# A change to a kernel

A Trainium2 kernel in raw Bass. Each change is traced through the code before it is run; then its result is given, and at the end why.

## The inputs

From the reference program:

~~~python
kernel_name = 'mk_perceiver_d1_seqx_r8_0be8db'
~~~

The reference program's inputs, by name, type and shape:

~~~text
x: float32 [1, 64, 512]
ctx_4096: float32 [1, 6272, 512]
L0_xattn_Wq: float32 [512, 4096]
L0_xattn_bq: float32 [4096]
L0_xattn_Wkv: float32 [512, 2048]
L0_xattn_bkv: float32 [2048]
L0_xattn_Wo: float32 [4096, 512]
L0_xattn_bo: float32 [512]
L0_attn_codes_attn: int32 [4, 512, 512]
L0_attn_scales_attn: float32 [4, 512, 8]
L0_attn_codes_gu: int32 [2, 1792, 512]
L0_attn_scales_gu: float32 [2, 1792, 8]
L0_attn_codes_down: int32 [512, 1792]
L0_attn_scales_down: float32 [512, 28]
L0_attn_lora_A_h: float32 [6, 16, 512]
L0_attn_lora_A_down: float32 [16, 1792]
L0_attn_lora_B_attn: float32 [4, 512, 16]
L0_attn_lora_B_gu: float32 [2, 1792, 16]
L0_attn_lora_B_down: float32 [512, 16]
L0_ffn_W_base: float32 [512, 512]
L0_ffn_b_base: float32 [512]
L0_ffn_enc0: float32 [32, 512]
L0_ffn_enc1: float32 [8, 512]
L0_ffn_coefs0: float32 [3, 512, 32]
L0_ffn_coefs1: float32 [3, 512, 8]
L0_ffn_mask0: bool [3, 512, 32]
L0_ffn_mask1: bool [3, 512, 8]
~~~

## The kernel

This version passes the check below. Parts that the changes do not touch are left out, as marked.

~~~python
from contextlib import ExitStack
import numpy as np
import concourse.bass as bass
from concourse import mybir
ALU = mybir.AluOpType
ACT = mybir.ActivationFunctionType
AX_X = mybir.AxisListType.X
F32 = mybir.dt.float32
F32R = mybir.dt.float32r
I32 = mybir.dt.int32
U16 = mybir.dt.uint16
U8 = mybir.dt.uint8
BF16 = mybir.dt.bfloat16
P = 128
HID = 512
KT = HID // P
TOK = 64
KEYS = 6272
D = 128
NKV = 8
G = 4
NH = NKV * G
ROWS = G * TOK
RT = ROWS // P
CT = 7
CHUNK = CT * P
NCH = KEYS // CHUNK
HALF = CHUNK // 2
SCALE = float(1.0 / np.sqrt(D))
FFN = 1792
FT = FFN // P
RANK = 16
R0, R1, NEXP = 32, 8, 3
RR = R0 + R1
QBLK = 64
# ... lines 36 to 39 left out
TW = 512
def lines_above():
    return [(NF4[p + 1] - NF4[p], NF4[p] - (NF4[p + 1] - NF4[p]) * p) for p in (8, 10, 12, 14)]
def lines_below():
    slopes = [NF4[p] - NF4[p + 1] for p in (0, 2, 4)] + [(NF4[5] - NF4[7]) / 2.0]
    return [(a, -NF4[p] - a * p) for a, p in zip(slopes, (0, 2, 4, 6))]
LINES = lines_above() + lines_below()
ATT_TILES = 4 * KT
GU_COLS = 2 * FFN // TW
GU_TILES = KT * GU_COLS
NT = ATT_TILES + GU_TILES + FT
EXTRA = NT - NCH * NKV
PIECE = CHUNK // 4
PIECES = KT * (CHUNK // PIECE)
PT_TILES = 4
PLACES = 5
FIRST_WQ_PIECE = 5
def ctx_piece(s, pair, place):
    if s > 0:
        piece = PLACES * pair + place
    elif pair == 0:
        piece = (0, 1, PIECES, PIECES, 2)[place]
    else:
        piece = PLACES * pair + place - 2
    return piece if piece < PIECES and s < NCH - 1 else None
EPS = 1e-5
HIGHEST = 3.0e38
def split_matmuls(nc, out, hi, lo, rhi, rlo, start=True, stop=True):
    nc.tensor.matmul(out, hi, rhi, start=start, stop=False)
    nc.tensor.matmul(out, hi, rlo, start=False, stop=False)
    return nc.tensor.matmul(out, lo, rhi, start=False, stop=stop)
def wait_apart(eng, sem, value, passed):
    eng.wait_ge(sem, value)
    eng.sem_inc(passed, 1)
def perceiver_block(nc, x, ctx_t, wq, bq, wkv, bk, bv, wo, bo, codes, scales, lora_a, lora_a_down, lora_b,
                    lora_b_down, w_base, b_base, enc, coefs, mask, fourier, ident_in, out):
    with ExitStack() as top:
        def sem(name):
            return top.enter_context(nc.semaphore(name))
        where = {}
        def sb(stack, name, shape, dt):
            handle = stack.enter_context(nc.sbuf_tensor(name, shape, dt))
            where[name] = nc.sbuf_base - 4 * int(np.prod(shape[1:]))
            return handle
        def psum(stack, name, shape):
            return stack.enter_context(nc.psum_tensor(name, shape, F32))
        weights = nc.dram_tensor("expanded_weights", [NT - EXTRA, P, TW], F32).ap()
        ident = sb(top, "ident", [P, P], F32)
        acc = sb(top, "acc", [P, NKV, RT, D], F32)
        denom = sb(top, "denom", [P, NKV, RT], F32)
        mins = sb(top, "mins", [P, NKV, RT, 4], F32)
        bv_sb = sb(top, "bv_sb", [P, NKV], F32)
        phase1 = ExitStack()
        wkv_hi = sb(phase1, "wkv_hi", [P, KT, 2 * NKV * D], F32R)
        wkv_lo = sb(phase1, "wkv_lo", [P, KT, 2 * NKV * D], F32R)
        q_hi = sb(phase1, "q_hi", [P, NKV, ROWS], F32R)
        q_lo = sb(phase1, "q_lo", [P, NKV, ROWS], F32R)
        bk_sb = sb(phase1, "bk_sb", [P, NKV], F32)
        ctx_st = sb(phase1, "ctx_st", [P, PIECE], F32)
        even_hi = sb(phase1, "ctx_even_hi", [P, KT, CHUNK], F32R)
        even_lo = sb(phase1, "ctx_even_lo", [P, KT, CHUNK], F32R)
        whole(nc, ctx_t, x, wq, bq, wkv, bk, bv, codes, scales, weights, wo, bo, lora_a, lora_a_down, lora_b, lora_b_down,
              w_base, b_base, enc, coefs, mask, fourier, ident_in, out, ident, acc, denom, mins, bk_sb, bv_sb, wkv_hi,
              wkv_lo, q_hi, q_lo, ctx_st, even_hi, even_lo, where, sem, sb, psum)
        phase1.close()
def whole(nc, ctx_t, x, wq, bq, wkv, bk, bv, codes, scales, weights, wo, bo, lora_a, lora_a_down, lora_b, lora_b_down,
          w_base, b_base, enc, coefs, mask, fourier, ident_in, out, ident, acc, denom, mins, bk_sb, bv_sb, wkv_hi,
          wkv_lo, q_hi, q_lo, ctx_st, even_hi, even_lo, where, sem, sb, psum):
    with ExitStack() as st:
        ctx_hi = [even_hi, sb(st, "ctx_odd_hi", [P, KT, CHUNK], F32R)]
        ctx_lo = [even_lo, sb(st, "ctx_odd_lo", [P, KT, CHUNK], F32R)]
        v_hi = sb(st, "v_hi", [P, CT, 2 * D], F32R)
        v_lo = sb(st, "v_lo", [P, CT, 2 * D], F32R)
        k_hi = sb(st, "k_hi", [P, CHUNK], F32R)
        k_lo = sb(st, "k_lo", [P, CHUNK], F32R)
        probs = sb(st, "probs", [P, RT, CHUNK], F32)
        pt_hi = sb(st, "pt_hi", [P, PT_TILES, ROWS], F32R)
        pt_lo = sb(st, "pt_lo", [P, PT_TILES, ROWS], F32R)
        probs_r = sb(st, "probs_r", [P, RT, CHUNK], F32R)
        ident_r = sb(st, "ident_r", [P, P], F32R)
        o_t = sb(st, "o_t", [P, ROWS], F32)
        small = sb(st, "drop_and_offsets", [P, RT + 4], F32)
        drop, offsets = small[:, 0:RT], small[:, RT:RT + 4]
        alpha = sb(st, "alpha", [P, 4, RT], F32)
        rowsum = sb(st, "rowsum", [P, 4, RT], F32)
        scale = sb(st, "scale", [P, TW], F32)
        code = sb(st, "code", [P, TW], I32)
        code16 = sb(st, "code16", [P, TW], BF16)
        slots = sb(st, "slots", [P, 6, TW], F32)
        p_kv = psum(st, "p_kv", [P, 2, 512])
        p_s = psum(st, "p_s", [P, 2, 512])
# ... lines 131 to 146 left out
        NB = NCH * NKV
        ACT_LINES = ((2, 2), (5, 5), (1, 1), (4, 4))
        SPLIT_TILE = 4
        def value_tiles(i):
            if i in (0, NB - 2):
                return range(CT)
            if i in (1, NB - 1):
                return range(0)
            return range(SPLIT_TILE) if i % 2 == 0 else range(SPLIT_TILE, CT)
# ... lines 156 to 166 left out
        def v_use(s, h, t):
            return kv_number["v", (NKV * s + h) // 2, t]
        def k_use(s, h, c):
            return kv_number["k", NKV * s + h, c]
        LAST_KV = v_use(NCH - 1, NKV - 2, CT - 1)
        def v_bank(i, t):
            if i == NB - 2 and t >= SPLIT_TILE:
                return 1 - t % 2
            return t % 2
        LATE_QUERY = 6
        def query_place(h):
            return p_o[:, 0:TW // 2] if h < LATE_QUERY else p_ot[:, 0:TW // 2]
        def k_place(h, c):
            return p_s[:, 0, 0:HALF] if c == 0 else p_kv[:, h % 2, 0:HALF]
        def s_place(h, c, r):
            return p_s[:, r, 0:HALF] if c == 0 else p_kv[:, r if h % 2 == 0 else 1 - r, 0:HALF]
        RING_ODD = 6
        WB = RING_ODD + 4 * (NKV // 2)
        WO_SLOTS = NH // 2
        SLOTS = (NH + NT - EXTRA) // 2 + KT // 2
        ITEMS = SLOTS + KT // 2
        GU_FIRST = ATT_TILES
        GU_PAIRS = GU_COLS // 2
        GU_STEPS = GU_PAIRS + 1
        LAST = GU_COLS - 1
        UPPER = slice(TOK, 2 * TOK)
        LOWER = slice(0, TOK)
        FOUR = range(WO_SLOTS + 3 * KT // 2, WO_SLOTS + 3 * KT // 2 + KT // 2)
        AHEAD = ((0, 3), (3, 6), (6, 9), (9, 12), (12, 14), (14, 16), (16, 18), (18, 22))
        SUMMED = range(WO_SLOTS, WO_SLOTS + 3 * KT // 2)
        LAST_I = NB - 1
        def over(name, shape, place, skip=0):
            return nc.alloc_sbuf_tensor_at(name, shape, F32, offset=where[place] + skip)
        wkv_raw = over("wkv_raw", [P, KT, 2 * NKV * D], "wkv_lo")
        ctx_raw = over("ctx_raw", [P, KT, CHUNK], "ctx_even_lo")
        wq_sb = [over(f"wq_{name}", [P, KT, TW], f"ctx_odd_{name}", 5 * CHUNK) for name in ("hi", "lo")]
        bq_sb = over("bq_sb", [P, NH], "ctx_odd_lo", 5 * CHUNK + 4 * KT * TW)
        xt = over("xt", [P, KT, TOK], "acc", 4 * 4 * ROWS)
        q_f = over("q_f", [P, ROWS], "acc", 5 * 4 * ROWS)
        q_part = over("q_part", [P, TW // 2], "acc", 6 * 4 * ROWS)
        x_in_sb = over("x_in_sb", [TOK, HID], "probs")
        xhat = over("xhat0", [TOK, HID], "probs", 4 * HID)
        stats0 = over("stats0", [TOK, 6], "probs", 8 * HID)
        mv0 = over("mv0", [TOK, 4], "probs", 8 * HID + 32)
        co = over("co", [P, KT, NEXP, RR], "ctx_odd_hi", RING_ODD * 2 * TW * 4)
        cm = over("cm", [P, KT, NEXP, RR], "ctx_odd_hi", RING_ODD * 2 * TW * 4 + 4 * TW)
        ws = over("ws", [P, KT, RR], "ctx_odd_hi", RING_ODD * 2 * TW * 4)
        mk = nc.alloc_sbuf_tensor_at("mk", [P, KT, NEXP, RR], U8, offset=where["ctx_st"] + 384)
        ring_odd = over("ring_odd", [P, RING_ODD, 2, TW], "ctx_odd_hi")
        extra = over("extra_tiles", [P, EXTRA, TW], "ctx_odd_hi", RING_ODD * 2 * TW * 4)
        ring_hi = over("ring_hi", [P, KT, 2 * NKV * D], "wkv_hi")
        ring_lo = over("ring_lo", [P, KT, 2 * NKV * D], "wkv_lo")
        def place_in_turn(place, tensors):
            got, skip = [], 0
            for name, shape in tensors:
                got.append(over(name, shape, place, skip))
                skip += -(-4 * int(np.prod(shape[1:])) // 32) * 32
            return got
        row = [P, TW // 2]
        turned_rows = [P, KT, TOK]
        ot, qkv_sum, x_sb, bo_sb, x_bo, la, lb_qkv, lb_o, e_o = place_in_turn("ctx_even_hi", (
# ... lines 228 to 234 left out
        y, y_xa, xb, sums, res, at, yt = place_in_turn("v_hi", (
            ("y", row), ("y_xa", row), ("xb", row), ("sums", row), ("res", row),
            ("at", turned_rows), ("yt", turned_rows)))
# ... lines 238 to 245 left out
        WO_BANK, TURN_BANK, RANK_BANK, QKV_BANK, DOWN_BANK = 2, 3, 4, 5, 7
        GU_BANKS = (5, 6, 2)
# ... lines 248 to 258 left out
        wkv_in = [sem(f"wkv_in{w}") for w in range(NKV + 1)]
# ... lines 260 to 263 left out
        HALF_COLS = [slice(i * TW // 2, (i + 1) * TW // 2) for i in range(2)]
        HALVES = (LOWER, UPPER)
# ... lines 266 to 272 left out
        late = [(lb_d[32 * i:32 * i + RANK, :], lora_b_down) for i in range(4)]
        late += [(bb_sb[HALVES[i], :], b_base[HALF_COLS[i]].partition_broadcast(TOK)) for i in range(2)]
        names = {}
        def tile_quarters(n):
            m = n % WB
            if m < RING_ODD:
                return ring_odd[:, m].rearrange("p t (b c) -> p (t b) c", b=2)
            pair, which = divmod(m - RING_ODD, 4)
            slab = ring_hi if which % 2 == 0 else ring_lo
            first = (which // 2 * NKV + 2 * pair) * D
            return slab[:, :, first:first + 2 * D]
        def last_use(m):
            if m < RING_ODD:
                return v_use(NCH - 2, NKV - 2, CT - 1)
            pair, which = divmod(m - RING_ODD, 4)
            if which < 2:
                return k_use(NCH - 1, 2 * pair, 1)
            return v_use(NCH - 1, 2 * pair, CT - 1)
        def tile_of(n, j):
            return tile_quarters(n)[:, 2 * j:2 * j + 2]
        def as_quarters(bank):
            return bank.rearrange("p (b c) -> p b c", b=2)
        def tile_number(n, j):
            tile = 2 * n - NH - (KT if n > FOUR[-1] else 0)
            pair, k = divmod((tile - GU_FIRST) // 2, KT)
            if tile >= GU_FIRST and pair < GU_PAIRS:
                return GU_FIRST + 2 * KT * pair + KT * j + k
            return tile + j
        def tile_source(n, j):
            if n < WO_SLOTS:
                return wo[2 * n + j]
            if n in FOUR:
                return fourier[:, 2 * (n - FOUR[0]) + j]
            if n >= SLOTS:
                return w_base[:, 2 * (n - SLOTS) + j]
            return weights[tile_number(n, j)]
        SECOND_KEY = NKV
        def wkv_piece(slab, w):
            if w == 0 or w == SECOND_KEY:
                return slab[:, :, (w // NKV) * D:(w // NKV + 1) * D]
            first = (w % 2 * NKV + w // 2 * 2) * D
            return slab[:, :, first:first + 2 * D]
        def wkv_turn(w):
            return 2 if w == SECOND_KEY else w if w < 2 else w + 1
        FIRST_PARTS = ((0, 0, 1), (0, 1, 1), (1, 0, 2), (2, 0, 1), (2, 1, 1), (3, 0, 1), (3, 1, 1))
        FIRST_DONE = ((1, 2), (3, 3), (4, 5), (6, 7))
        def place_of(k):
            return 2 * (k % 2) + k // 2
        TURNS = ("z", "a", "y", "z2")
        def step(name):
            if name not in names:
                names[name] = sem(name)
            return names[name]
        block = st.enter_context(nc.Block())
        @block.sync
        def _(sp):
            def load_ctx(s, piece, first=False):
                if not first:
                    sp.wait_ge(ctx_split, PIECES * (s - 1) + piece)
                k, q = piece // 4, piece % 4
                sp.dma_start(ctx_st[:], ctx_t[s, k, :, q * PIECE:(q + 1) * PIECE]).then_inc(ctx_in, 16)
            def codes_of(n, first=False):
                if not first:
                    sp.wait_ge(code_narrow, n)
                sp.dma_start(code[:], codes[n]).then_inc(code_in, 16)
            def scales_of(n, first=False):
                if not first:
                    sp.wait_ge(scaled, n)
                for b in range(2):
                    sp.dma_start(scale[b * QBLK:(b + 1) * QBLK, :],
                                 scales[n, b].partition_broadcast(QBLK)).then_inc(scale_in, 16)
            def load_slot(n):
                if n >= WB:
                    old = n - WB
                    if old in SUMMED:
                        sp.wait_ge(step("qkv_summed"), max(1, old - SUMMED[0] - KT + 1))
                    else:
                        sp.wait_ge(w_used, old + 1 if old < SUMMED[0] else old + 1 - len(SUMMED))
                if WO_SLOTS <= n < SLOTS and n not in FOUR:
                    sp.wait_ge(weight_out, 16 * (tile_number(n, 1) + 1))
                for j in range(2):
                    sp.dma_start(tile_of(n, j), as_quarters(tile_source(n, j))).then_inc(w_in[n % WB], 16)
            def tile_out(n):
                sp.wait_ge(scaled, n + 1)
                sp.dma_start(weights[n], slots[:, 3, :]).then_inc(weight_out, 16)
            def move_probs(i):
                if i > 0:
                    sp.wait_ge(pt_psum, 4 * i)
                for r in range(RT):
                    sp.wait_ge(exp_ready, 2 * i + 1 + r)
                    sp.dma_start(probs_r[:, r].bitcast(F32), probs[:, r]).then_inc(probs_moved, 16)
            def ring_slots(h):
                first, end = AHEAD[h]
                sp.wait_ge(kv_psum, max(last_use(m) for m in range(first, end)) + 1)
                for n in range(first, end):
                    load_slot(n)
            def load_wq(h):
                if h >= 2:
                    sp.wait_ge(q_psum, h - 1)
                sp.dma_start(wq_sb[h % 2][:], wq[:, :, h * TW:(h + 1) * TW]).then_inc(wq_in[h % 2], 16)
            def load_wkv(w):
                sp.dma_start(wkv_piece(wkv_raw, w), wkv_piece(wkv, w)).then_inc(wkv_in[w], 16)
            sp.dma_start(x_in_sb[:], x).then_inc(x_in, 16)
            sp.dma_start(ctx_raw[:, 0], ctx_t[0, 0]).then_inc(first_in[0], 16)
            sp.dma_start(ident[:], ident_in).then_inc(ident_in_sb, 16)
            sp.dma_start(ctx_raw[:, 2], ctx_t[0, 2]).then_inc(first_in[2], 16)
            load_wq(0)
            load_wkv(1)
            load_wq(1)
            codes_of(0, True)
            scales_of(0, True)
# ... lines 384 to 387 left out
            def chunk(s, last):
                for pair in range(NKV // 2):
                    n = NKV * s + 2 * pair
                    start = n == 0
                    def load(place):
                        piece = ctx_piece(s, pair, place)
                        if piece is not None:
                            load_ctx(s + 1, piece, start and piece == 0)
# ... lines 396 to 469 left out
        def _(pool):
            def split_ctx(s, piece, half):
                n, k = PIECES * (s - 1) + piece, piece // 4
                keys = slice(piece % 4 * PIECE, (piece % 4 + 1) * PIECE)
                wait_apart(pool, ctx_rounded, n + 1, pool_passed)
                nc.gpsimd.tensor_tensor(ctx_lo[half][:, k, keys], ctx_st[:], ctx_hi[half][:, k, keys].bitcast(F32),
                                        ALU.subtract).then_inc(ctx_split, 1)
            def narrow(n, first=False):
                wait_apart(pool, code_in, 16 * (n + 1), pool_passed)
                if not first:
                    wait_apart(pool, act_lines, 4 * n, pool_passed)
                    wait_apart(pool, pool_lines, 4 * n, pool_passed)
                nc.gpsimd.tensor_copy(code16[:], code[:]).then_inc(code_narrow, 1)
            def line(j, slot):
                nc.gpsimd.tensor_scalar(slots[:, slot, :], code16[:], LINES[j][0], LINES[j][1], ALU.mult,
                                        ALU.add).then_inc(pool_lines, 1)
            def first_lines(n, first=False):
                wait_apart(pool, code_narrow, n + 1, pool_passed)
                if not first:
                    wait_apart(pool, scaled, n, pool_passed)
                line(0, 0)
                if not first:
                    wait_apart(pool, weight_out, 16 * min(n, NB), pool_passed)
                line(3, 3)
            def last_lines(n):
                wait_apart(pool, merged, 6 * n + 2, pool_passed)
                line(7, 1)
                line(6, 3)
            def join(n):
# ... lines 499 to 507 left out
                place = slots[:, 3, :] if n < NB else extra[:, n - NB, :]
                nc.gpsimd.tensor_tensor(place, slots[:, 0, :], scale[:], ALU.mult).then_inc(scaled, 1)
            def sum_coefs():
                wait_apart(pool, coef_in, 32, pool_passed)
                nc.gpsimd.tensor_copy(cm[:], mk[:]).then_inc(masked, 1)
                wait_apart(pool, masked, 1, pool_passed)
                nc.gpsimd.tensor_tensor(cm[:], cm[:], co[:], ALU.mult).then_inc(masked, 1)
                wait_apart(pool, masked, 2, pool_passed)
                nc.gpsimd.tensor_tensor(ws[:], cm[:, :, 0, :], cm[:, :, 1, :], ALU.add).then_inc(masked, 1)
                wait_apart(pool, masked, 3, pool_passed)
                nc.gpsimd.tensor_tensor(ws[:], ws[:], cm[:, :, 2, :], ALU.add).then_inc(summed, 1)
            def add_rowsum(i, h):
                wait_apart(pool, alpha_ready, i + 1, pool_passed)
                nc.gpsimd.tensor_tensor(denom[:, h, :], denom[:, h, :], alpha[:, h % 4, :], ALU.mult).then_inc(
                    denom_scaled, 1)
                wait_apart(pool, denom_scaled, i + 1, pool_passed)
                wait_apart(pool, exp_ready, 2 * i + 2, pool_passed)
                nc.gpsimd.tensor_tensor(denom[:, h, :], denom[:, h, :], rowsum[:, h % 4, :], ALU.add).then_inc(
                    denom_summed, 1)
            for k, (j, _) in enumerate(ACT_LINES):
# ... lines 528 to 532 left out
            for dst, src in ((bq_sb, bq), (bk_sb, bk), (bv_sb, bv)):
                pool.dma_start(dst[:], src).then_inc(vecs_in, 16)
            pool.dma_start(ident_r[:], ident_in).then_inc(ident_r_in, 16)
            narrow(0, True)
            first_lines(0, True)
            def chunk(s, par, last):
                for pair in range(NKV // 2):
                    n = NKV * s + 2 * pair
                    def split(place):
                        piece = ctx_piece(s, pair, place)
                        if piece is not None:
                            split_ctx(s + 1, piece, 1 - par)
# ... lines 545 to 587 left out
                               scales[NB + 1, b].partition_broadcast(QBLK)).then_inc(step("last_scale_in"), 16)
            first_lines(NB + 1)
            last_lines(NB + 1)
            join(NB + 1)
        @block.tensor
        def _(pe):
            def project_keys(place, half, h, c, k):
                cols = slice(h * D, (h + 1) * D)
                keys = slice(c * HALF, (c + 1) * HALF)
                m = split_matmuls(nc, place, wkv_hi[:, k, cols], wkv_lo[:, k, cols],
                                  ctx_hi[half][:, k, keys], ctx_lo[half][:, k, keys],
                                  start=(k == 0), stop=(k == KT - 1))
                if k == KT - 1:
                    m.then_inc(kv_psum, 1)
            def turn_output(i):
                pe.wait_ge(o_out, i + 1)
                if i == 0:
                    pe.wait_ge(q_biased, NKV)
                else:
                    pe.wait_ge(ot_added, i)
                for r in range(RT):
                    m = nc.tensor.transpose(p_ot[:, r * D:(r + 1) * D], o_t[:, r * P:(r + 1) * P], ident[:])
                m.then_inc(ot_psum, 1)
# ... lines 611 to 626 left out
            def query_product(h):
                pe.wait_ge(wq_in[h % 2], 16 * (h // 2 + 1))
                if h >= LATE_QUERY:
                    pe.wait_ge(q_biased, h)
                elif h >= 1:
                    pe.wait_ge(q_out, h)
                for k in range(KT):
                    for i in range(2):
                        m = nc.tensor.matmul(query_place(h)[HALVES[i], :], xt[:, k], wq_sb[h % 2][:, k, HALF_COLS[i]],
                                             start=(k == 0), stop=(k == KT - 1))
                m.then_inc(q_psum, 1)
            def query_turn(h):
                pe.wait_ge(q_out, h + 1)
                if h >= 1:
                    pe.wait_ge(q_biased, h)
                for k in range(2):
                    m = nc.tensor.transpose(p_ot[:, ROWS + k * P:ROWS + (k + 1) * P], q_part[:, k * D:(k + 1) * D], ident[:])
                m.then_inc(q_turned, 1)
            def scores(i, h):
                if i < NKV:
                    pe.wait_ge(q_split, h + 1)
                for c in range(2):
                    use = kv_number["k", i - 1, c]
                    pe.wait_ge(kv_split, (LAST_KV if i == NB - 1 and c == 1 else use) + 1)
                    for r in range(RT):
                        m = split_matmuls(nc, s_place(h, c, r), q_hi[:, h, r * P:(r + 1) * P],
                                          q_lo[:, h, r * P:(r + 1) * P], k_hi[:, c * HALF:(c + 1) * HALF],
                                          k_lo[:, c * HALF:(c + 1) * HALF])
                        m.then_inc(scores_psum, 1)
            def value_tile(i, h, half, t):
                use = kv_number["v", i // 2, t]
                pe.wait_ge(scores_out, 4 * i + 4)
                pe.wait_ge(kv_split, use - 1)
                pair = h // 2 * 2
                cols = slice((NKV + pair) * D, (NKV + pair + 2) * D)
                for k in range(KT):
                    keys = slice(t * P, (t + 1) * P)
                    m = split_matmuls(nc, p_kv[:, v_bank(i, t), 0:2 * D], ctx_hi[half][:, k, keys],
                                      ctx_lo[half][:, k, keys], wkv_hi[:, k, cols], wkv_lo[:, k, cols],
                                      start=(k == 0), stop=(k == KT - 1))
                m.then_inc(kv_psum, 1)
            def weigh_values(i, first, last):
                if first == 0 and i > 0:
                    pe.wait_ge(o_out, i)
                pe.wait_ge(pt_split, 4 * i + (2 if last <= PT_TILES else 4))
                pe.wait_ge(kv_split, kv_number["v", i // 2, last - 1] + 1)
                d = slice((i % 2) * D, (i % 2 + 1) * D)
                for t in range(first, last):
                    m = split_matmuls(nc, p_o[:, 0:ROWS], v_hi[:, t, d], v_lo[:, t, d], pt_hi[:, t % PT_TILES],
                                      pt_lo[:, t % PT_TILES], start=(t == 0), stop=(t == CT - 1))
                if last == CT:
                    m.then_inc(o_psum, 1)
            used = [0]
            def next_slot():
                n = used[0]
                used[0] += 1
                pe.wait_ge(w_in[n % WB], 32 * (n // WB + 1))
                return n
            def stream(bank, lhs, first, last=False):
                n = next_slot()
                for j in range(2):
                    for i in range(2):
                        m = nc.tensor.matmul(bank[HALVES[i], 0:TW // 2], lhs[j], tile_of(n, j)[:, i],
                                             start=(first and j == 0), stop=(last and j == 1))
                m.then_inc(w_used, 1)
            def stream_apart(bank, lhs, first):
                n = next_slot()
                for j in range(2):
                    m = nc.tensor.matmul(as_quarters(bank[HALVES[j], :]), lhs, tile_of(n, j), start=first, stop=False)
                m.then_inc(w_used, 1)
            def turn(src, dst):
                for k in range(2):
                    m = nc.tensor.transpose(dst[:, k * P:(k + 1) * P], src[:, k * P:(k + 1) * P], ident[:])
                m.then_inc(step("turned"), 1)
            def mean_and_turn(n, src):
                pe.wait_ge(step("rows"), n + 1)
                nc.tensor.matmul(pb[RANK_BANK][:, 2 * P:2 * P + TOK], row_sums[:, n:n + 1].broadcast_to([P, P]),
                                 two_idents[:], start=True, stop=True).then_inc(step("mean_psum"), 1)
                turn(src, pb[TURN_BANK])
            def swap_moments(n):
                pe.wait_ge(step("moments"), n + 1)
                for i in range(2):
                    m = nc.tensor.matmul(pb[TURN_BANK][HALVES[i], 3 * P:3 * P + 6], ident[:, HALVES[1 - i]],
                                         stats[:, n, 0], start=True, stop=True)
                m.then_inc(step("swapped"), 1)
            def into_rank(dst, lhs, rhs, name):
                for k in range(len(lhs)):
                    m = nc.tensor.matmul(dst, lhs[k], rhs[k], start=(k == 0), stop=(k == len(lhs) - 1))
                m.then_inc(step(name), 1)
            wo_psum, qkv_psum, down_psum = pb[WO_BANK], pb[QKV_BANK], pb[DOWN_BANK]
            def turn_attention(h):
                pe.wait_ge(divided, h + 1)
                if h >= 2:
                    pe.wait_ge(attn_t, h - 1)
                for r in range(RT):
                    m = nc.tensor.transpose(pb[h % 2][:, r * P:(r + 1) * P], acc[:, h, r, :], ident[:])
                m.then_inc(attn_turned, 1)
            def add_low_rank(bank, lhs, rhs):
                for i in range(2):
                    m = nc.tensor.matmul(bank[HALVES[i], 0:TW // 2], lhs, rhs[:, HALF_COLS[i]], start=False, stop=True)
                return m
            def project_out(h, half=None):
                pe.wait_ge(attn_t, h + 1)
                for g in range(0, G, 2) if half is None else (2 * half,):
                    stream(wo_psum, [ot[:, h, (g + j) * TOK:(g + j + 1) * TOK] for j in range(2)], h + g == 0,
                           h == NKV - 1 and g == G - 2)
            def next_keys(i, h, half, c):
                nh, nhalf = (h + 1, half) if h + 1 < NKV else (0, 1 - half)
                if c == 0:
                    pe.wait_ge(scores_out, 4 * i + 1)
                else:
                    pe.wait_ge(scores_out, 4 * i + 4)
                    pe.wait_ge(kv_split, kv_number["k", i, 1] - 1)
                for k in range(KT):
                    project_keys(k_place(h, c), nhalf, nh, c, k)
            def first_block(h, half):
# ... lines 743 to 756 left out
                query_product(4)
                pe.wait_ge(wkv_split, wkv_turn(SECOND_KEY) + 1)
                next_keys(0, h, half, 0)
                query_turn(4)
# ... lines 761 to 850 left out
            def fold(k):
                slot = FOUR[k // 2]
                pe.wait_ge(w_in[slot % WB], 32 * (slot // WB + 1))
                for i in range(2):
                    m = nc.tensor.matmul(pb[DOWN_BANK][i * TOK:i * TOK + RR, 0:TW // 2], ws[:, k, :],
                                         tile_of(slot, k % 2)[:, i], start=(k == 0), stop=(k == KT - 1))
                return m
# ... lines 858 to 908 left out
            def turn_gated(c):
                pe.wait_ge(step("h_ready"), c + 1)
                if c >= 2:
                    pe.wait_ge(step("h_t"), c - 1)
                for j in range(2 if c < GU_PAIRS else 1):
                    m = nc.tensor.transpose(pb[c % 2][:, j * P:(j + 1) * P], gate[:, c % 2, 4, j * P:(j + 1) * P],
                                            ident[:])
                m.then_inc(step("h_turned"), 1)
# ... lines 917 to 947 left out
            def low_down(first, last):
                for t in range(first, last):
                    group = t % 4 * 32
                    m = nc.tensor.matmul(pb[RANK_BANK][group:group + RANK, 0:TOK], lad[:, t], ht[:, t], start=(t < 4),
                                         stop=(t >= FT - 4))
                return m
# ... lines 954 to 995 left out
        def _(act):
            def round_kv(use, dst, src, bias=None):
                act.wait_ge(kv_psum, use + 1)
                nc.scalar.activation(dst, src, ACT.Identity, bias=0.0 if bias is None else bias).then_inc(kv_rounded, 1)
            def round_keys(i, h, c):
                nh = (h + 1) % NKV
                round_kv(kv_number["k", i, c], k_hi[:, c * HALF:(c + 1) * HALF], k_place(h, c), bk_sb[:, nh:nh + 1])
            def round_values(i, t):
                round_kv(kv_number["v", i // 2, t], v_hi[:, t], p_kv[:, v_bank(i, t), 0:2 * D])
            def round_probs(i, c):
                act.wait_ge(pt_psum, 4 * i + c + 1)
                n, at = min(2, CT - 2 * c), 2 * c % PT_TILES
                nc.scalar.activation(pt_hi[:, at:at + n, :].rearrange("p t q -> p (t q)"),
                                     p_t[:, c % 2, 0:n * ROWS], ACT.Copy).then_inc(pt_rounded, 1)
            def output_out(i):
                act.wait_ge(o_psum, i + 1)
                if i == 1:
                    act.wait_ge(ot_psum, i)
                nc.scalar.activation(o_t[:], p_o[:, 0:ROWS], ACT.Copy).then_inc(o_out, 1)
            def round_ctx(s, h, par, place):
                piece = ctx_piece(s, h // 2, place)
                if piece is None:
                    return
                if s == 0 and piece == FIRST_WQ_PIECE:
                    act.wait_ge(q_split, NKV)
                act.wait_ge(ctx_in, 16 * (PIECES * s + piece + 1))
                keys = slice(piece % 4 * PIECE, (piece % 4 + 1) * PIECE)
                nc.scalar.activation(ctx_hi[1 - par][:, piece // 4, keys], ctx_st[:], ACT.Copy).then_inc(ctx_rounded, 1)
            def lines(n, first=0, last=4):
                act.wait_ge(code_narrow, n + 1)
                for k, (j, slot) in enumerate(ACT_LINES[first:last], first):
                    if n >= 1:
                        if k < 3:
                            act.wait_ge(merged, 6 * (n - 1) + 3 + k)
                        else:
                            act.wait_ge(joined, n)
                    nc.scalar.activation(slots[:, slot, :], code16[:], ACT.Identity, bias=offsets[:, k:k + 1],
                                         scale=LINES[j][0]).then_inc(act_lines, 1)
            def load_table(function, place):
                nc.scalar.activation(spare[:, place:place + 1], ident[:, 0:1], function)
            def root(n):
                act.wait_ge(step("variance"), n + 1)
                nc.scalar.activation(mv[:, n, 3:4], mv[:, n, 2:3], ACT.Sqrt).then_inc(step("deviation"), 1)
            def divide(h):
                act.wait_ge(inverted, h + 1)
                act.wait_ge(ot_added, (NCH - 1) * NKV + h + 1)
                for r in range(RT):
                    m = nc.scalar.activation(acc[:, h, r, :], acc[:, h, r, :], ACT.Copy, scale=denom[:, h, r:r + 1])
                m.then_inc(divided, 1)
            def query_out(h):
                act.wait_ge(q_psum, h + 1)
                if h >= 1:
                    act.wait_ge(q_turned, h)
                nc.scalar.activation(q_part[:], query_place(h), ACT.Copy).then_inc(q_out, 1)
            def round_first(k, c, n):
                act.wait_ge(first_in[k], 16)
                keys = slice(c * HALF, (c + n) * HALF)
                nc.scalar.activation(even_hi[:, k, keys], ctx_raw[:, k, keys], ACT.Copy).then_inc(first_rounded, 1)
            def round_wkv(w):
                act.wait_ge(wkv_in[w], 16)
                nc.scalar.activation(wkv_piece(wkv_hi, w), wkv_piece(wkv_raw, w), ACT.Copy).then_inc(wkv_rounded, 1)
            def weigh(i, h, half, r):
                now = 0 if half else 3
                if r == 0:
                    act.wait_ge(max_ready, i + 1)
                    nc.scalar.activation(alpha[:, h % 4, :], drop, ACT.Exp).then_inc(alpha_ready, 1)
                nc.scalar.activation(probs[:, r, :], probs[:, r, :], ACT.Exp, bias=mins[:, h, r, now:now + 1],
                                     scale=-1.0, accum_out=rowsum[:, h % 4, r:r + 1]).then_inc(exp_ready, 1)
# ... lines 1064 to 1131 left out
                round_probs(i - 1, 2)
                round_probs(i - 1, 3)
                divide(NKV - 3)
                output_out(i - 1)
                for c in range(2):
                    round_probs(i, c)
                divide(NKV - 2)
                for c in range(2, 4):
                    round_probs(i, c)
            act.dma_start(wkv_piece(wkv_raw, 0), wkv_piece(wkv, 0)).then_inc(wkv_in[0], 16)
            for k in (1, 3):
                act.dma_start(ctx_raw[:, k], ctx_t[0, k]).then_inc(first_in[k], 16)
            act.dma_start(wkv_piece(wkv_raw, SECOND_KEY), wkv_piece(wkv, SECOND_KEY)).then_inc(wkv_in[SECOND_KEY], 16)
            round_wkv(0)
            act.wait_ge(var_ready, 1)
            nc.scalar.activation(mv0[:, 3:4], mv0[:, 2:3], ACT.Sqrt).then_inc(std_ready, 1)
            for k, c, n in FIRST_PARTS:
                round_first(k, c, n)
            act.wait_ge(offsets_ready, 1)
            nc.scalar.activation(alpha[:, 3, 0:1], offsets[:, 0:1], ACT.Exp)
            act.wait_ge(vecs_in, 48)
            for c in range(2):
                round_keys(-1, NKV - 1, c)
# ... lines 1155 to 1167 left out
            root(0)
            act.wait_ge(w_used, WO_SLOTS + len(FOUR))
            nc.scalar.activation(w_four[:], pb[DOWN_BANK][:, 0:TW // 2], ACT.Copy, scale=0.5).then_inc(step("folded_out"), 1)
            load_table(ACT.Exp, 1)
            lines(NB + 1)
            for c in range(GU_STEPS):
                w = 2 * P if c < GU_PAIRS else P
                act.wait_ge(step("gu_psum"), c + 1)
                if c >= 2:
                    act.wait_ge(step("one_plus"), c - 1)
                nc.scalar.activation(gate[:, c % 2, 0, 0:w], pb[GU_BANKS[c % 3]][:, 0:w], ACT.Exp,
                                     scale=-1.0).then_inc(step("exp_gate"), 1)
            load_table(ACT.Sqrt, 2)
            root(1)
            act.wait_ge(step("final"), 1)
            act.dma_start(out[:, HALF_COLS[1]], res[UPPER, :]).then_inc(step("stored"), 16)
        @block.vector
        def _(dve):
            def split_kv(use, dst, src, hi, bias=None):
                dve.wait_ge(kv_rounded, use + 1)
                if bias is None:
                    nc.vector.tensor_tensor(dst, src, hi.bitcast(F32), ALU.subtract).then_inc(kv_split, 1)
                else:
                    nc.vector.scalar_tensor_tensor(dst, src, bias, hi.bitcast(F32), ALU.add,
                                                   ALU.subtract).then_inc(kv_split, 1)
            def split_keys(i, h, c):
                nh, keys = (h + 1) % NKV, slice(c * HALF, (c + 1) * HALF)
                split_kv(kv_number["k", i, c], k_lo[:, keys], k_place(h, c), k_hi[:, keys], bk_sb[:, nh:nh + 1])
            def split_values(i, t):
                split_kv(kv_number["v", i // 2, t], v_lo[:, t], p_kv[:, v_bank(i, t), 0:2 * D], v_hi[:, t])
            def split_probs(i, c):
                dve.wait_ge(pt_rounded, 4 * i + c + 1)
                n, at = min(2, CT - 2 * c), 2 * c % PT_TILES
                nc.vector.tensor_tensor(pt_lo[:, at:at + n, :].rearrange("p t q -> p (t q)"),
                                        p_t[:, c % 2, 0:n * ROWS],
                                        pt_hi[:, at:at + n, :].rearrange("p t q -> p (t q)").bitcast(F32),
                                        ALU.subtract).then_inc(pt_split, 1)
            def add_output(i, h):
                dve.wait_ge(alpha_ready, i + 1)
                dve.wait_ge(ot_psum, i + 1)
                par = h % 4
                for r in range(RT):
                    m = nc.vector.scalar_tensor_tensor(acc[:, h, r, :], acc[:, h, r, :], alpha[:, par, r:r + 1],
                                                       p_ot[:, r * D:(r + 1) * D], ALU.mult, ALU.add)
                m.then_inc(ot_added, 1)
            def score_stats(i, h, half):
# ... lines 1214 to 1216 left out
                for c in range(2):
                    for r in range(RT):
                        dve.wait_ge(scores_psum, 4 * i + 2 * c + r + 1)
                        nc.vector.tensor_scalar(probs[:, r, c * HALF:(c + 1) * HALF], s_place(h, c, r), -SCALE, None,
                                                ALU.mult, ALU.min,
                                                accum_out=mins[:, h, r, 1 + c:2 + c]).then_inc(scores_out, 1)
                dve.wait_ge(scores_out, 4 * i + 4)
                nc.vector.tensor_reduce(mins[:, h, :, now], mins[:, h, :, half:half + 3],
                                        AX_X, ALU.min).then_inc(stat_step, 1)
                dve.wait_ge(stat_step, i + 1)
                nc.vector.tensor_tensor(drop, mins[:, h, :, now], mins[:, h, :, 3 - now], ALU.subtract).then_inc(
                    max_ready, 1)
            def larger(slot, other):
                nc.vector.tensor_tensor(slots[:, slot, :], slots[:, slot, :], slots[:, other, :], ALU.max).then_inc(merged, 1)
            def larger_or_zero(slot, other):
                nc.vector.scalar_tensor_tensor(slots[:, slot, :], slots[:, slot, :], 0.0, slots[:, other, :], ALU.max,
                                               ALU.max).then_inc(merged, 1)
# ... lines 1234 to 1253 left out
            def invert(h):
                dve.wait_ge(denom_summed, (NCH - 1) * NKV + h + 1)
                nc.vector.reciprocal(denom[:, h, :], denom[:, h, :]).then_inc(inverted, 1)
            def attention_t(h):
                dve.wait_ge(attn_turned, h + 1)
                nc.vector.tensor_scalar(ot[:, h, :], pb[h % 2][:, 0:ROWS], bv_sb[:, h:h + 1], None,
                                        ALU.add).then_inc(attn_t, 1)
            pairs = KT // 2
            def sum_quarters(n):
                return qkv_sum[:, 2 * n:2 * n + 2].rearrange("p t (b c) -> p (t b) c", b=2)
            def sum_q_k(n):
                q, k = WO_SLOTS + n, WO_SLOTS + pairs + n
                for p in (q, k):
                    dve.wait_ge(w_in[p % WB], 32 * (p // WB + 1))
                nc.vector.tensor_tensor(sum_quarters(n), tile_quarters(q), tile_quarters(k),
                                        ALU.add).then_inc(step("q_k_summed"), 1)
            def sum_v(n):
                p = WO_SLOTS + 2 * pairs + n
                dst = sum_quarters(n)
                dve.wait_ge(step("q_k_summed"), n + 1)
                dve.wait_ge(w_in[p % WB], 32 * (p // WB + 1))
                nc.vector.tensor_tensor(dst, dst, tile_quarters(p), ALU.add).then_inc(step("qkv_summed"), 1)
            def sum_rows(n, dst, bank, other):
                nc.vector.scalar_tensor_tensor(dst[:], bank[:, 0:TW // 2], 1.0, other[:], ALU.mult, ALU.add,
                                               accum_out=row_sums[:, n:n + 1]).then_inc(step("rows"), 1)
# ... lines 1279 to 1289 left out
            def spread(n):
                dve.wait_ge(step("swapped"), n + 1)
                nc.vector.tensor_copy(stats[:, n, 1], pb[TURN_BANK][:, 3 * P:3 * P + 6]).then_inc(step("both_moments"), 1)
                dve.wait_ge(step("both_moments"), n + 1)
                nc.vector.bn_aggr(mv[:, n, 0:2], stats[:, n]).then_inc(step("aggregate"), 1)
                dve.wait_ge(step("aggregate"), n + 1)
                nc.vector.tensor_scalar(mv[:, n, 2:3], mv[:, n, 1:2], EPS, None, ALU.add).then_inc(step("variance"), 1)
            def inverse(n):
                dve.wait_ge(step("deviation"), n + 1)
                nc.vector.reciprocal(mv[:, n, 2:3], mv[:, n, 3:4]).then_inc(step("inverse"), 1)
            def turned(name, dst, bank):
                dve.wait_ge(step("turned"), TURNS.index(name) + 1)
                nc.vector.tensor_copy(dst[:], bank[:, 0:KT * TOK].rearrange("p (k t) -> p k t", k=KT)).then_inc(
                    step("copied"), 1)
            def finish_query(h):
# ... lines 1305 to 1313 left out
                dve.wait_ge(q_biased, h + 1)
                nc.vector.tensor_copy(q_hi[:, h], q_f[:]).then_inc(q_rounded, 1)
                dve.wait_ge(q_rounded, h + 1)
                nc.vector.tensor_tensor(q_lo[:, h], q_f[:], q_hi[:, h].bitcast(F32), ALU.subtract).then_inc(q_split, 1)
            def split_first(part, k, c, n):
                dve.wait_ge(first_rounded, part + 1)
                keys = slice(c * HALF, (c + n) * HALF)
                nc.vector.tensor_tensor(even_lo[:, k, keys], ctx_raw[:, k, keys], even_hi[:, k, keys].bitcast(F32),
                                        ALU.subtract).then_inc(first_split, 1)
            def split_wkv(w):
                dve.wait_ge(wkv_rounded, wkv_turn(w) + 1)
                nc.vector.tensor_tensor(wkv_piece(wkv_lo, w), wkv_piece(wkv_raw, w), wkv_piece(wkv_hi, w).bitcast(F32),
                                        ALU.subtract).then_inc(wkv_split, 1)
# ... lines 1327 to 1528 left out
def fourier_matrix(n):
    t = np.arange(n)
    rows = np.zeros((n, n))
    rows[0] = 1.0 / np.sqrt(n)
    for f in range(1, (n - 1) // 2 + 1):
        rows[2 * f - 1] = np.sqrt(2.0 / n) * np.cos(2 * np.pi * f * t / n)
        rows[2 * f] = np.sqrt(2.0 / n) * np.sin(2 * np.pi * f * t / n)
    rows[n - 1] = (1.0 - 2.0 * (t % 2)) / np.sqrt(n)
    return rows.astype(np.float32)
def kernel(**inputs):
# ... lines 1539 to 1543 left out
    def k_tiles(m):
        return m.reshape(-1, P, m.shape[1]).transpose(1, 0, 2)
    def weight_tiles(m):
        o, i = m.shape
        return m.T.reshape(i // P, P, o // TW, TW).transpose(0, 2, 1, 3).reshape(-1, P, TW)
    def scale_tiles(m):
        o, b = m.shape
        return m.T.reshape(b // 2, 2, o // TW, TW).transpose(0, 2, 1, 3).reshape(-1, 2, TW)
    def all_tiles(f, att, gate_up, down):
        both = gate_up.reshape(2, GU_COLS, TW // 2, -1).transpose(1, 0, 2, 3).reshape(GU_COLS, TW, -1)
        return _np.concatenate([f(m) for m in att] + [f(m) for m in both] + [f(down)])
# ... lines 1555 to 1567 left out
        "wkv": k_tiles(a["L0_xattn_Wkv"]),
# ... lines 1569 to 1588 left out
    for name, m in laid.items():
        m = _np.ascontiguousarray(m)
        arrays[f"in_{name}"] = m
        args.append(nc.dram_tensor(f"in_{name}", m.shape, _mybir.dt.from_np(m.dtype), kind="ExternalInput").ap())
    args.append(nc.dram_tensor("out_x", (TOK, HID), _mybir.dt.float32, kind="ExternalOutput").ap())
# ... lines 1594 to 1597 left out
~~~

## The check

Each version is built for the chip and then run in the instruction-level simulator with its race detector on. The run must end, and the outputs must be finite and agree with the reference within bounds. A version can fail by a data race, a semaphore race, a deadlock, NaN or inf, wrong values, a read of memory that it has not written, or a refusal by the build. The simulator fills memory that was never written with NaN and refuses most reads of bytes that still belong to an earlier tile. The race detector takes semaphore waits and drains, with what follows from them, as order. Queue order serves between TensorE's matmuls and transposes, except in the row-tile case below; on another engine it does not order a compute instruction's write after an earlier compute instruction's read, whatever the distance. It also counts as data races, when nothing orders them, two engines on one PSUM bank and 32-partition quadrant, reads included; two matmuls from different row tiles of one tiling mode into one bank and quadrant; and two Pool instructions in which different Q7 cores both read or both write the same 16 partitions, the cores being counted from each operand's start partition. A wait on an engine's compute instruction covers its earlier compute instructions. Most reads of SBUF or PSUM bytes last written under another tensor's name are refused, padding included.

## Change 1, to the kernel above

~~~diff
--- before.py
+++ after.py
@@ -62,6 +62,10 @@
     else:
         piece = PLACES * pair + place - 2
     return piece if piece < PIECES and s < NCH - 1 else None
+KEY_WEIGHTS = KT * NKV * D + 32
+WKV = KEY_WEIGHTS + KT * NKV * D
+def key_and_value_weights(slab):
+    return [slab[:, at:at + KT * NKV * D].rearrange("p (k c) -> p k c", k=KT) for at in (KEY_WEIGHTS, 0)]
 EPS = 1e-5
 HIGHEST = 3.0e38
 def split_matmuls(nc, out, hi, lo, rhi, rlo, start=True, stop=True):
@@ -86,25 +90,27 @@
         weights = nc.dram_tensor("expanded_weights", [NT - EXTRA, P, TW], F32).ap()
         ident = sb(top, "ident", [P, P], F32)
         acc = sb(top, "acc", [P, NKV, RT, D], F32)
-        denom = sb(top, "denom", [P, NKV, RT], F32)
-        mins = sb(top, "mins", [P, NKV, RT, 4], F32)
-        bv_sb = sb(top, "bv_sb", [P, NKV], F32)
         phase1 = ExitStack()
-        wkv_hi = sb(phase1, "wkv_hi", [P, KT, 2 * NKV * D], F32R)
-        wkv_lo = sb(phase1, "wkv_lo", [P, KT, 2 * NKV * D], F32R)
+        wkv_hi = sb(phase1, "wkv_hi", [P, WKV], F32R)
+        ctx_st = sb(phase1, "ctx_st", [P, PIECE], F32)
+        wkv_lo = sb(phase1, "wkv_lo", [P, WKV], F32R)
         q_hi = sb(phase1, "q_hi", [P, NKV, ROWS], F32R)
         q_lo = sb(phase1, "q_lo", [P, NKV, ROWS], F32R)
         bk_sb = sb(phase1, "bk_sb", [P, NKV], F32)
-        ctx_st = sb(phase1, "ctx_st", [P, PIECE], F32)
+        bv_sb = sb(phase1, "bv_sb", [P, NKV], F32)
+        denom = sb(phase1, "denom", [P, NKV, RT], F32)
+        mins = sb(phase1, "mins", [P, NKV, RT, 4], F32)
+        small = sb(phase1, "drop_and_offsets", [P, RT + 6], F32)
+        ident_r = sb(phase1, "ident_r", [P, P], F32R)
         even_hi = sb(phase1, "ctx_even_hi", [P, KT, CHUNK], F32R)
         even_lo = sb(phase1, "ctx_even_lo", [P, KT, CHUNK], F32R)
         whole(nc, ctx_t, x, wq, bq, wkv, bk, bv, codes, scales, weights, wo, bo, lora_a, lora_a_down, lora_b, lora_b_down,
               w_base, b_base, enc, coefs, mask, fourier, ident_in, out, ident, acc, denom, mins, bk_sb, bv_sb, wkv_hi,
-              wkv_lo, q_hi, q_lo, ctx_st, even_hi, even_lo, where, sem, sb, psum)
+              wkv_lo, q_hi, q_lo, ctx_st, ident_r, small, even_hi, even_lo, where, sem, sb, psum)
         phase1.close()
 def whole(nc, ctx_t, x, wq, bq, wkv, bk, bv, codes, scales, weights, wo, bo, lora_a, lora_a_down, lora_b, lora_b_down,
           w_base, b_base, enc, coefs, mask, fourier, ident_in, out, ident, acc, denom, mins, bk_sb, bv_sb, wkv_hi,
-          wkv_lo, q_hi, q_lo, ctx_st, even_hi, even_lo, where, sem, sb, psum):
+          wkv_lo, q_hi, q_lo, ctx_st, ident_r, small, even_hi, even_lo, where, sem, sb, psum):
     with ExitStack() as st:
         ctx_hi = [even_hi, sb(st, "ctx_odd_hi", [P, KT, CHUNK], F32R)]
         ctx_lo = [even_lo, sb(st, "ctx_odd_lo", [P, KT, CHUNK], F32R)]
@@ -116,9 +122,7 @@
         pt_hi = sb(st, "pt_hi", [P, PT_TILES, ROWS], F32R)
         pt_lo = sb(st, "pt_lo", [P, PT_TILES, ROWS], F32R)
         probs_r = sb(st, "probs_r", [P, RT, CHUNK], F32R)
-        ident_r = sb(st, "ident_r", [P, P], F32R)
         o_t = sb(st, "o_t", [P, ROWS], F32)
-        small = sb(st, "drop_and_offsets", [P, RT + 4], F32)
         drop, offsets = small[:, 0:RT], small[:, RT:RT + 4]
         alpha = sb(st, "alpha", [P, 4, RT], F32)
         rowsum = sb(st, "rowsum", [P, 4, RT], F32)
@@ -197,7 +201,8 @@
         LAST_I = NB - 1
         def over(name, shape, place, skip=0):
             return nc.alloc_sbuf_tensor_at(name, shape, F32, offset=where[place] + skip)
-        wkv_raw = over("wkv_raw", [P, KT, 2 * NKV * D], "wkv_lo")
+        wkv_raw = key_and_value_weights(over("wkv_raw", [P, WKV], "wkv_lo"))
+        wkv_hi, wkv_lo = key_and_value_weights(wkv_hi), key_and_value_weights(wkv_lo)
         ctx_raw = over("ctx_raw", [P, KT, CHUNK], "ctx_even_lo")
         wq_sb = [over(f"wq_{name}", [P, KT, TW], f"ctx_odd_{name}", 5 * CHUNK) for name in ("hi", "lo")]
         bq_sb = over("bq_sb", [P, NH], "ctx_odd_lo", 5 * CHUNK + 4 * KT * TW)
@@ -307,11 +312,16 @@
                 return w_base[:, 2 * (n - SLOTS) + j]
             return weights[tile_number(n, j)]
         SECOND_KEY = NKV
+        def wkv_columns(w):
+            if w == 0 or w == SECOND_KEY:
+                return 0, slice((w // NKV) * D, (w // NKV + 1) * D)
+            return w % 2, slice(w // 2 * 2 * D, (w // 2 * 2 + 2) * D)
         def wkv_piece(slab, w):
-            if w == 0 or w == SECOND_KEY:
-                return slab[:, :, (w // NKV) * D:(w // NKV + 1) * D]
-            first = (w % 2 * NKV + w // 2 * 2) * D
-            return slab[:, :, first:first + 2 * D]
+            part, cols = wkv_columns(w)
+            return slab[part][:, :, cols]
+        def wkv_source(w):
+            part, cols = wkv_columns(w)
+            return wkv[:, :, part * NKV * D + cols.start:part * NKV * D + cols.stop]
         def wkv_turn(w):
             return 2 if w == SECOND_KEY else w if w < 2 else w + 1
         FIRST_PARTS = ((0, 0, 1), (0, 1, 1), (1, 0, 2), (2, 0, 1), (2, 1, 1), (3, 0, 1), (3, 1, 1))
@@ -371,7 +381,7 @@
                     sp.wait_ge(q_psum, h - 1)
                 sp.dma_start(wq_sb[h % 2][:], wq[:, :, h * TW:(h + 1) * TW]).then_inc(wq_in[h % 2], 16)
             def load_wkv(w):
-                sp.dma_start(wkv_piece(wkv_raw, w), wkv_piece(wkv, w)).then_inc(wkv_in[w], 16)
+                sp.dma_start(wkv_piece(wkv_raw, w), wkv_source(w)).then_inc(wkv_in[w], 16)
             sp.dma_start(x_in_sb[:], x).then_inc(x_in, 16)
             sp.dma_start(ctx_raw[:, 0], ctx_t[0, 0]).then_inc(first_in[0], 16)
             sp.dma_start(ident[:], ident_in).then_inc(ident_in_sb, 16)
@@ -594,7 +604,7 @@
             def project_keys(place, half, h, c, k):
                 cols = slice(h * D, (h + 1) * D)
                 keys = slice(c * HALF, (c + 1) * HALF)
-                m = split_matmuls(nc, place, wkv_hi[:, k, cols], wkv_lo[:, k, cols],
+                m = split_matmuls(nc, place, wkv_hi[0][:, k, cols], wkv_lo[0][:, k, cols],
                                   ctx_hi[half][:, k, keys], ctx_lo[half][:, k, keys],
                                   start=(k == 0), stop=(k == KT - 1))
                 if k == KT - 1:
@@ -658,11 +668,11 @@
                 pe.wait_ge(scores_out, 4 * i + 4)
                 pe.wait_ge(kv_split, use - 1)
                 pair = h // 2 * 2
-                cols = slice((NKV + pair) * D, (NKV + pair + 2) * D)
+                cols = slice(pair * D, (pair + 2) * D)
                 for k in range(KT):
                     keys = slice(t * P, (t + 1) * P)
                     m = split_matmuls(nc, p_kv[:, v_bank(i, t), 0:2 * D], ctx_hi[half][:, k, keys],
-                                      ctx_lo[half][:, k, keys], wkv_hi[:, k, cols], wkv_lo[:, k, cols],
+                                      ctx_lo[half][:, k, keys], wkv_hi[1][:, k, cols], wkv_lo[1][:, k, cols],
                                       start=(k == 0), stop=(k == KT - 1))
                 m.then_inc(kv_psum, 1)
             def weigh_values(i, first, last):
@@ -1138,10 +1148,10 @@
                 divide(NKV - 2)
                 for c in range(2, 4):
                     round_probs(i, c)
-            act.dma_start(wkv_piece(wkv_raw, 0), wkv_piece(wkv, 0)).then_inc(wkv_in[0], 16)
+            act.dma_start(wkv_piece(wkv_raw, 0), wkv_source(0)).then_inc(wkv_in[0], 16)
             for k in (1, 3):
                 act.dma_start(ctx_raw[:, k], ctx_t[0, k]).then_inc(first_in[k], 16)
-            act.dma_start(wkv_piece(wkv_raw, SECOND_KEY), wkv_piece(wkv, SECOND_KEY)).then_inc(wkv_in[SECOND_KEY], 16)
+            act.dma_start(wkv_piece(wkv_raw, SECOND_KEY), wkv_source(SECOND_KEY)).then_inc(wkv_in[SECOND_KEY], 16)
             round_wkv(0)
             act.wait_ge(var_ready, 1)
             nc.scalar.activation(mv0[:, 3:4], mv0[:, 2:3], ACT.Sqrt).then_inc(std_ready, 1)
~~~

### Trace

1. The hunks, in order.
 - Constants: `KEY_WEIGHTS = KT * NKV * D + 32` = 4128 and `WKV` = 8224 floats. `key_and_value_weights` gives two [P, 4, 1024] views, keys at 4128 and values at 0.
 - Allocation: wkv_hi and wkv_lo become [P, 8224]. ctx_st now sits between them. bv_sb, denom, mins, small (RT+6) and ident_r move into phase1.
 - Signatures of `whole`, and removal of the old ident_r and small.
 - wkv_raw, wkv_hi and wkv_lo become pairs of views.
 - `wkv_columns`, `wkv_piece` and `wkv_source`; `load_wkv` and two Activation DMAs use them.
 - `project_keys` reads index 0, `value_tile` reads index 1.
 - Not in the diff: `ring_hi`, `ring_lo`, `tile_quarters`, `last_use`, `ring_slots`.

2. Are the views and operands legal? 4128 + 4096 = 8224, so the key view ends exactly at the tensor's end. `"p (k c) -> p k c"` with k=4 gives c=1024. A stationary operand `wkv_hi[0][:, k, cols]` is [128, 128], and a moving operand `wkv_hi[1][:, k, cols]` is [128, 256]; both have unit step. The partition comes from dim 0. These are fine.

3. Does the source match the destination?
 - w=0 gives part 0, cols 0..127, source 0..127.
 - w=8 gives part 0, cols 128..255, source 128..255.
 - w=1 gives part 1, cols 0..255, source 1024..1279; the old `first` was (8+0)*128 = 1024.
 - w=2 gives part 0, cols 256..511, old first 256.
 - w=7 gives part 1, cols 768..1023, source 1792..2047, old first (8+6)*128 = 1792.

 Values and columns agree. `value_tile` with pair 6 reads cols 768..1023 of the value view. The projections compute what they did before.

4. Is every weight byte written under its own name before use? wkv_hi is written by `round_wkv` through `wkv_piece(wkv_hi, w)`, and wkv_lo by `split_wkv`. Both run over all pieces with the same semaphores. The 32-float gap is read by neither the key view nor the value view, so its NaN stays unread by the projections.

5. Do the moved small tensors keep their lifetime? phase1 closes only after `whole` returns, so nothing reuses denom, mins or bv_sb through the allocator. `mk` takes 4*3*40 = 480 bytes at ctx_st+384, ending at 864 of 896. `drop` is cols 0..1 and `offsets` cols 2..5 of 8. Overlays in omitted lines 238 to 245 could lie over the moved tensors, and those are not visible.

6. Space, in bytes.
 - ident 512, acc 8192, wkv 65792, q 16384: 90880.
 - bk, bv, denom, mins 384, ctx_st 896: 92160.
 - four ctx 57344: 149504; v 14336: 163840; k 7168: 171008.
 - probs 7168, pt 8192, probs_r 7168: 193536.
 - ident_r 512, o_t 1024, small, alpha, rowsum 96: 195168.
 - scale, code, code16, slots 17408: 212576.

 The Trainium skill's SBUF page gives about 208 KiB usable on trn2, which is about 212,800 bytes, so only some 200 remain. It fits on the printed allocations; lines 131 to 146 are unseen.

7. Which bytes does the late weight ring take now? The code still reads `ring_hi = over("ring_hi", [P, KT, 2 * NKV * D], "wkv_hi")`, so element (k, c) is at 2048k + c. A slot covers `slab[:, :, first:first + 2 * D]`. In the old layout this was exactly the key or value columns of one pair for all four k, which is what `last_use` relies on. For m=6 (pair 0, which 0, first 0) the floats are now:
 - 0..255: values, k=0, pair 0.
 - 2048..2303: values, k=2, pair 0.
 - 4096..4351: the gap, then keys k=0, cols 0..223.
 - 6144..6399: minus 4128 is 2016..2271, which is keys k=1, cols 992..1023, and k=2, cols 0..223.

 Cols 992..1023 belong to head 7.

8. Does the wait cover head 7? `ring_slots(2)` has AHEAD (6, 9), so m = 6, 7, 8. The wait is `kv_psum >= max(last_use) + 1`. Slots 6 and 7 have which < 2 and give `k_use(6, 0, 1)`; slot 8 has which = 2 and gives `v_use(6, 0, 6)`. The latter is pair 0's last value tile in the last chunk, made by `value_tiles(49)`. Head 7's keys are projected by `next_keys` at i=54, reading `wkv_hi[0][:, k, 896:1024]` for k = 0..3. That is five blocks after the point the wait reaches. The SP DMA for m=6 therefore writes part of a weight that TensorE has yet to read. m=7 does the same in wkv_lo, and m=8 (first 1024) hits keys k=0 at 5120-4128 = 992 and k=2 at 3040, again head 7.

9. Could something else order them? A safe order would need the DMA to wait for block 54's projection. The only printed waits on this path are the kv_psum wait and, in `load_slot`, the ones under `if n >= WB`. WB is 6 + 16 = 22, so n=6 skips them. `weight_out` concerns slots from WO_SLOTS=16. No printed PE wait in `next_keys` names w_in. The call place of `ring_slots` is in omitted `chunk` or `last_block`; only an extremely late call would save it, against the name AHEAD.

10. A middle pair as well. m=10 (pair 1, which 0, first 256) covers floats 256..511 and 2304..2559, values of pair 1 for k=0 and 2. `ring_slots(3)` waits for the larger of `v_use(6, 0, 6)` and `k_use(6, 2, 1)`, the key projection of block 50. Tiles 4..6 of pair 1 are computed in block 51 from those same values. So by the wait of `ring_slots` alone, a key slot can be filled while its value weights are still needed. For pair 3, m=18 writes values 768..1023 of k=0 and 2 under `ring_slots(7)`. Its range (18, 22) includes value slots 20 and 21, so there the wait does cover the value use.

11. What shows first? The printed lines show no semaphore chain between the DMA write and the later matmul read of one SBUF range, and an unordered pair is a data race whatever the timing. If the DMA lands first, the bytes also carry ring_hi's name and a refused read is the competing report, with wrong scores behind it. As far as the printed lines show: The unordered pair is the fault present on every schedule.

12. The projections, the source mapping and the printed space hold. The unchanged ring overlay no longer lines up with the new weight layout, and `last_use` frees bytes that head 7's keys and, by that wait alone, later value tiles still need. The forecast is a data race between SP's ring loads and TensorE's weight reads in the last chunk, with a stale-name read as second candidate.

Verdict before the run: it fails with a data race (chance of passing: 5 in 100).

### Result

The version read memory that it had not written, or went out of bounds.

~~~text
RuntimeError: Attempt to read data for sbuf tensor wkv_hi (id: 8) accessed memory that's potentially conflicting with
  - ring_hi_67 (line 203, 
~~~

## Trying a fix

Steps 7, 8 and 10 found it: the old ring view misses the new key and value pairs. `wkv_hi` (id 8) is the weight still read, `ring_hi_67` its early overwriter; 203 is the return line of `over`. The cut message names no slot. `ring_lo` needs the same repair.

~~~diff
--- before.py
+++ after.py
@@ -220,6 +220,6 @@
         ring_odd = over("ring_odd", [P, RING_ODD, 2, TW], "ctx_odd_hi")
         extra = over("extra_tiles", [P, EXTRA, TW], "ctx_odd_hi", RING_ODD * 2 * TW * 4)
-        ring_hi = over("ring_hi", [P, KT, 2 * NKV * D], "wkv_hi")
-        ring_lo = over("ring_lo", [P, KT, 2 * NKV * D], "wkv_lo")
+        ring_hi = key_and_value_weights(over("ring_hi", [P, WKV], "wkv_hi"))
+        ring_lo = key_and_value_weights(over("ring_lo", [P, WKV], "wkv_lo"))
         def place_in_turn(place, tensors):
             got, skip = [], 0
@@ -285,6 +285,6 @@
             pair, which = divmod(m - RING_ODD, 4)
             slab = ring_hi if which % 2 == 0 else ring_lo
-            first = (which // 2 * NKV + 2 * pair) * D
-            return slab[:, :, first:first + 2 * D]
+            first = 2 * pair * D
+            return slab[which // 2][:, :, first:first + 2 * D]
         def last_use(m):
             if m < RING_ODD:
~~~

Each ring slot again covers exactly the four k blocks of one pair's keys or values, which `last_use` assumes, so the waits free only finished weights. The overlays end with their slabs and add no space. The remaining risk is a left-out line that indexes the ring as one tensor, or an overlay that relied on the old neighbours of `ctx_st` or `ident_r`. A pass is the likelier outcome. Chance of passing: 80 in 100.

The patched version passed the check.

The pass confirms the realigned ring views and the new slot indexing, not run on a chip. The patch cures the fault in `ring_hi` and `ring_lo` alike, adds no wait and keeps the new weight layout. Neither slab was patched alone. "Each ring slot" is too wide: slots 0 to 5 lie in `ring_odd`. The forecast's risks from left-out lines were guesses, and the run showed no fault from them.

## Why change 1 failed

The deciding rule is the check's: most reads of bytes last written under another tensor's name are refused, and a matmul's read of `wkv_hi` is one of them. Slot 8 of step 8, with head 7's key projection in block 54, is the likely pair, since that projection starts with keys k=0. Before the change, ring and weights had one shape, so `last_use` freed exactly the bytes a slot took. On a chip the later matmul could multiply by other weights (not run).

The trace in hindsight. Steps 7 and 8 reached the real overlap. Step 11 chose the wrong report: "The unordered pair is the fault present on every schedule." The pair is in fact ordered: SP issues slot 8 before `move_probs(51)`, and TensorE waits for that `probs_moved` count in `turn_probs` before block 54, so the ring's bytes are in place first and the name check is what refuses the read. `load_slot` adds no wait before slot 8 to the `kv_psum` wait of `ring_slots`, whose call place is left out, and the matmuls that use the overwritten bytes come only in block 54, after the DMA has landed. That made the refusal the stronger candidate.

Step 10 counted the middle pair as well, though its read in block 51 is over before slot 10 is loaded, since `tile_out(51)` comes first in `chunk`. Step 4 asked only who writes `wkv_hi` before its first use, not who wrote the bytes last before its final use. The middle-pair overlap has the same root, and the patched version does not have it.

To carry over. When a tensor's layout changes, recompute every overlay placed on it by address, and compare each reused range with the last read its wait covers. Where waits order a write under the new name before a late read under the old one, expect the refused read; where nothing orders the two, expect the race report.
